# A change to a kernel

A Trainium2 kernel in raw Bass. Each change is traced through the code before it is run; then its result is given, and at the end why.

## The inputs

From the reference program:

~~~python
kernel_name = 'mk_seq_postln_d1_jaxref_r4_c2d5fe'
~~~

The reference program's inputs, by name, type and shape:

~~~text
L0_attn_x: float32 [16, 512, 256]
L0_attn_Wq: float32 [256, 256]
L0_attn_Wk: float32 [256, 256]
L0_attn_Wv: float32 [256, 256]
L0_attn_Wo: float32 [256, 256]
L0_ffn_k0: bool [512, 1024]
L0_ffn_k1: bool [1024, 1024]
L0_ffn_k2: bool [1024, 256]
L0_ffn_s0: float32 []
L0_ffn_s1: float32 []
L0_ffn_s2: float32 []
~~~

## The kernel

This version passes the check below. Parts that the changes do not touch are left out, as marked.

~~~python
from contextlib import ExitStack
import numpy as np
import concourse.bass as bass
from concourse import mybir
from concourse.alu_op_type import AluOpType as ALU
# ... lines 6 to 11 stand in the diff
H = 16
DH = D // H
C = T // P
G = D // P
PAIRS = P // (2 * DH)
F = 1024
FT = F // P
PHI_EPS = 1e-6
LN_EPS = 1e-5
CLAMP = 18.0
X_SCALE = 2.0 ** 11
# ... lines 23 to 37 stand in the diff
    ctx = ExitStack()
    with ctx:
        def sb(name, shape, dt=F32):
            return ctx.enter_context(nc.sbuf_tensor(name, shape, dt))
        def sem(name):
            return ctx.enter_context(nc.semaphore(name))
        def tally(name, per):
            return Tally(sem(name), per)
# ... lines 46 to 57 stand in the diff
        s_raw = sb("s_raw", [P, 3])
        s_neg = sb("s_neg", [P, 3])
# ... lines 60 to 63 left out
        out_scale = sb("out_scale", [P, 2])
        phi_eps = sb("phi_eps", [P, 1])
        consts = sb("consts", [P, 2])
        xt_sb = sb("xt_sb", [P, G, T])
        x_sb = sb("x_sb", [P, C, D])
# ... lines 69 to 83 stand in the diff
        mv1 = sb("mv1", [P, C, 2])
        rs1 = sb("rs1", [P, C, 2])
        x1 = sb("x1", [P, C, D])
        x1h = sb("x1h", [P, C, D], F16)
        x1l = sb("x1l", [P, C, D], F16)
        x1_keep = sb("x1_keep", [P, C, D])
# ... lines 90 to 100 stand in the diff
        att_ps = [bank("att_ps0"), bank("att_ps1")]
        s_ps = [bank("s_ps0"), bank("s_ps1")]
        h1_ps = ffn_ps + s_ps
        num_ps = bank("num_ps")
        kv_ps = bank("kv_ps")
        num_v = num_ps[:, 0:G * P].rearrange("p (g t) -> p g t", g=G)
        kv_v = kv_ps[:, 0:G * P].rearrange("p (g t) -> p g t", g=G)
        wk_in, wq_in, wvo_in = sem("wk_in"), sem("wq_in"), sem("wvo_in")
        const_in, k0_in, k1_in, k2_in = sem("const_in"), sem("k0_in"), sem("k1_in"), sem("k2_in")
        scal = sem("scal")
        lnc_ready = sem("lnc_ready")
        zeroed = sem("zeroed")
        w0_ready, w12_ready = sem("w0_ready"), sem("w12_ready")
        xt_in = tally("xt_in", 16)
        x_in = [tally(f"x_in{c}", 16) for c in range(C)]
        y_out = [tally(f"y_out{c}", 16) for c in range(C)]
        att_full = tally("att_full", ATT_JOBS)
        clamped = tally("clamped", 4)
        exped = tally("exped", 4)
# ... lines 120 to 131 stand in the diff
        den_ready = tally("den_ready", G)
        rden_ready = tally("rden_ready", C)
        attn_ready = tally("attn_ready", C)
        ln1_sum = tally("ln1_sum", C)
        ln1_step = tally("ln1_step", 2 * C)
# ... lines 137 to 141 left out
        x1_kept = tally("x1_kept", 1)
        x1t_ready = [tally(f"x1t_ready{i}", 1) for i in range(2)]
        high_ready = tally("high_ready", 2 * FT)
        low_ready = tally("low_ready", 2 * FT)
        ln2_sum = tally("ln2_sum", C)
# ... lines 147 to 157 stand in the diff
                sp.wait_ge(att_full.sem, att_full.at(b - 1, 6))
                load_x(b)
                for c in range(C):
                    sp.wait_ge(ln1_sum.sem, ln1_sum.at(b - 1, c + 1))
                    load_rows(b, c)
            def store(f):
                for c in range(C):
                    sp.wait_ge(y_ready.sem, y_ready.at(f, c + 1))
                    sp.dma_start(out_rows[f, :, c, :], y[:, c, :]).then_inc(y_out[c].sem, 16)
            sp.dma_start(wk[:], wk_t.rearrange("(g p) n -> p g n", p=P)).then_inc(wk_in, 16)
            load_x(0)
            sp.dma_start(wq[:], wq_t.rearrange("(g p) n -> p g n", p=P)).then_inc(wq_in, 16)
            sp.dma_start(wv[:], wv_t.rearrange("(g p) n -> p g n", p=P)).then_inc(wvo_in, 16)
# ... lines 171 to 183 stand in the diff
                sp.wait_ge(y_out[c].sem, y_out[c].at(B, 16))
        @block.tensor
        def _(pe):
            def att_bank(b, n, first=False):
                if n >= 12:
                    pe.wait_ge(ln1_sum.sem, ln1_sum.at(b, n - 11))
                elif n >= 10:
# ... lines 191 to 200 stand in the diff
            def hidden1_bank(f, m):
# ... lines 202 to 208 stand in the diff
            def ffn_bank(f, n):
                if n >= 4 + 2 * FT:
                    pe.wait_ge(ln2_sum.sem, ln2_sum.at(f, C + n - 3 - 2 * FT))
                elif n >= 4 + FT:
                    pe.wait_ge(low_ready.sem, low_ready.at(f, n - 3))
                elif n >= 2 + FT:
                    pe.wait_ge(low_ready.sem, low_ready.at(f, n - 5))
# ... lines 216 to 229 stand in the diff
                        mm = pe.matmul(ps[:, i * D:(i + 1) * D], xt_sb[:, d, c * P:(c + 1) * P], wv[:, d, :],
                                       start=(d == 0), stop=(d == G - 1))
                mm.then_inc(att_full.sem, 1)
            def transpose_k(b, n, chunks):
                ps = att_bank(b, n)
                pe.wait_ge(feat.sem, feat.at(b, 2))
                for i, c in enumerate(chunks):
                    for g in range(G):
# ... lines 238 to 260 stand in the diff
                    for g in range(G):
# ... lines 262 to 275 stand in the diff
                if c < C - 1:
                    pe.wait_ge(kt_ready.sem, kt_ready.at(b, c + 1))
                    for g in range(G):
                        v = vpad[:, c, g * PAIRS:(g + 1) * PAIRS, :].rearrange(
                            "p a (q e) -> p a q e", e=DH)[:, :, 0:4:3, :]
                        mm = pe.matmul(kv_v[:, g, :], k_tok[:, c, g * P:(g + 1) * P], v,
                                       start=(c == 0 and g == 0), stop=True, skip_group_check=True)
                    mm.then_inc(kv_full.sem, 1)
            def project_out(b, c):
                ps = att_bank(b, 10 + c)
                pe.wait_ge(attn_ready.sem, attn_ready.at(b, c + 1))
                for g in range(G):
                    mm = pe.matmul(ps[:, 0:D], attn[:, g, :], wo[:, g, :],
                                   start=(g == 0), stop=(g == G - 1))
                mm.then_inc(att_full.sem, 1)
            def transpose_x1(f, half):
                ps = ffn_bank(f, half)[:].bitcast(F16).rearrange("p (c h g t) -> p c h g t", c=2, h=2, g=G)
                pe.wait_ge(x1l_ready.sem, x1l_ready.at(f, 2 * half + 2))
                for i in range(2):
                    for h, part in enumerate((x1h, x1l)):
                        for g in range(G):
                            mm = pe.transpose(ps[:, i, h, g, :],
                                              part[:, 2 * half + i, g * P:(g + 1) * P], ident16[:])
                mm.then_inc(ffn_full.sem, 1)
            def hidden1(f, m):
                ps = hidden1_bank(f, m)
# ... lines 302 to 304 left out
                for d in range(G):
                    for h in range(2):
# ... lines 307 to 323 stand in the diff
                for d in range(FT):
                    if c == 0:
                        pe.wait_ge(low_ready.sem, low_ready.at(f, FT + d + 1))
                    for h in range(2):
                        mm = pe.matmul(ps[:, 0:D], h2[:, h, d, c * P:(c + 1) * P], w2[:, d, :],
                                       start=(d == 0 and h == 0), stop=(d == FT - 1 and h == 1))
                mm.then_inc(ffn_full.sem, 1)
            def step(b, f):
# ... lines 332 to 398 stand in the diff
            pe.wait_ge(w12_ready, 2 * FT)
            with pe.Fori(0, B - 1) as f:
                step(f + 1, f)
            step(None, B - 1)
        @block.scalar
        def _(act):
            def exp_log(b, n):
                s = soft[:, n % 2, :]
                act.wait_ge(clamped.sem, clamped.at(b, n + 1))
# ... lines 408 to 415 stand in the diff
                    of = att_ps[half][:, i * D:(i + 1) * D].rearrange("p (a q e) -> p a q e", q=2, e=DH)
                    act.activation(to, of, ACT.Copy).then_inc(v_ready.sem, 1)
            def keep_k(b, n, chunks):
                act.wait_ge(att_full.sem, att_full.at(b, n + 1))
                for i, c in enumerate(chunks):
                    act.activation(k_tok[:, c, :], att_ps[n % 2][:, i * D:(i + 1) * D],
                                   ACT.Copy).then_inc(kt_ready.sem, 1)
            def denominator(b, g):
                act.wait_ge(att_full.sem, att_full.at(b, 9 + g))
                act.activation(den[:, g, :], att_ps[g][:], ACT.Identity, bias=phi_eps[:]).then_inc(den_ready.sem, 1)
            def high_x1(b, c):
                act.wait_ge(x1_ready.sem, x1_ready.at(b, c + 1))
                act.activation(x1h[:, c, :], x1[:, c, :], ACT.Copy, scale=X_SCALE).then_inc(x1h_ready.sem, 1)
            def keep_x1(f):
                act.wait_ge(x1_ready.sem, x1_ready.at(f, C))
                act.wait_ge(ln2_sum.sem, ln2_sum.at(f, C))
                act.activation(x1_keep[:], x1[:], ACT.Copy).then_inc(x1_kept.sem, 1)
            def keep_x1t(f):
                act.wait_ge(ffn_full.sem, ffn_full.at(f, 1))
                act.activation(x1t[:, :, :, 0:2 * P].rearrange("p h g (c t) -> p c (h g) t", c=2),
                               ffn_ps[0][:].bitcast(F16).rearrange("p (c h t) -> p c h t", c=2, h=2 * G),
                               ACT.Copy).then_inc(x1t_ready[0].sem, 1)
            def high(f, layer, m):
                n = layer * FT + m
                act.wait_ge(ffn_full.sem, ffn_full.at(f, 2 + n + 1))
                to, of = ((h1, h1_ps[m % 4]), (h2, ffn_ps[m % 2]))[layer]
                act.activation(to[:, 0, m, :], of[:], ACT.Relu).then_inc(high_ready.sem, 1)
# ... lines 443 to 492 stand in the diff
                act.wait_ge(k2_in, 16)
                for d in range(FT):
                    act.activation(w1[:, d, :], k1_raw[:, d, :], ACT.Identity, bias=c1[:, 1:2],
                                   scale=c1[:, 0:1]).then_inc(w12_ready, 1)
# ... lines 497 to 503 stand in the diff
            act.dma_start(s_raw[:], s_in).then_inc(const_in, 16)
            act.sem_inc(x1_kept.sem, 1)
            act.sem_inc(ln2_sum.sem, C)
            for c in range(C):
                act.sem_inc(y_out[c].sem, 16)
# ... lines 509 to 511 left out
            with act.Fori(0, B - 1) as f:
                step(f + 1, f)
            step(None, B - 1)
# ... lines 515 to 521 stand in the diff
                dve.wait_ge(logged.sem, logged.at(b, n + 1))
                to = (kf, qf)[n // 2][:, n % 2, :]
                dve.scalar_tensor_tensor(out=to, in0=soft[:, n % 2, :], scalar=PHI_EPS,
                                         in1=att_ps[n % 2][:], op0=ALU.add, op1=ALU.max).then_inc(feat.sem, 1)
# ... lines 526 to 545 stand in the diff
                                  ALU.mult).then_inc(kv_ready.sem, 1)
            def statistics(b, c, r, st, mv, step_):
                dve.bn_stats(st[:, 0:6], r[:, c, :]).then_inc(step_.sem, 1)
                dve.wait_ge(step_.sem, step_.at(b, 2 * c + 1))
                dve.tensor_copy(st[:, 6:7], st[:, 0:1])
                dve.bn_aggr(mv[:, c, :], st[:, 0:6]).then_inc(step_.sem, 1)
            def norm1(b, c):
                n = 10 + c
                dve.wait_ge(att_full.sem, att_full.at(b, n + 1))
# ... lines 555 to 559 left out
            def normalise1(b, c):
                dve.wait_ge(ln1_stat.sem, ln1_stat.at(b, 2 * c + 2))
                dve.wait_ge(x1_kept.sem, x1_kept.at(b, 1))
                dve.tensor_scalar(x1[:, c, :], r1[:, c, :], mv1[:, c, 0:1], rs1[:, c, 1:2], ALU.subtract,
# ... lines 564 to 571 stand in the diff
                dve.scalar_tensor_tensor(out=x1l[:, c, :], in0=x1[:, c, :], scalar=X_SCALE,
                                         in1=x1h[:, c, :], op0=ALU.mult,
                                         op1=ALU.subtract).then_inc(x1l_ready.sem, 1)
# ... lines 575 to 579 left out
            def low(f, layer, m):
                n = layer * FT + m
                to, of = ((h1, h1_ps[m % 4]), (h2, ffn_ps[m % 2]))[layer]
                dve.wait_ge(high_ready.sem, high_ready.at(f, n + 1))
                dve.scalar_tensor_tensor(out=to[:, 1, m, :], in0=of[:], scalar=0.0,
                                         in1=to[:, 0, m, :], op0=ALU.max,
                                         op1=ALU.subtract).then_inc(low_ready.sem, 1)
            def norm2(f, c):
# ... lines 588 to 675 stand in the diff
                for g in range(G):
                    dve.tensor_tensor(w0[:, g, :], k0_raw[:, g, :], k0_raw[:, G + g, :],
                                      ALU.subtract).then_inc(scal, 1)
                dve.wait_ge(scal, 10)
                for g in range(G):
                    dve.tensor_scalar(w0[:, g, :], w0[:, g, :], c0[:], None, ALU.mult).then_inc(w0_ready, 1)
            dve.sem_inc(s_done.sem, 2)
            dve.memset(phi_eps[:], PHI_EPS).then_inc(scal, 1)
            dve.memset(vpad[:], 0.0).then_inc(zeroed, 1)
            dve.wait_ge(const_in, CONST_IN)
            dve.tensor_scalar(s_neg[:], s_raw[:], 0.0, None, ALU.is_lt).then_inc(scal, 1)
            dve.wait_ge(scal, 2)
            dve.scalar_tensor_tensor(out=s_sign[:], in0=s_raw[:], scalar=0.0, in1=s_neg[:], op0=ALU.is_gt,
                                     op1=ALU.subtract).then_inc(scal, 1)
            dve.wait_ge(scal, 3)
            dve.tensor_tensor(s_abs[:], s_raw[:], s_sign[:], ALU.mult).then_inc(scal, 1)
            dve.tensor_scalar(c1[:, 0:1], s_sign[:, 1:2], 2 * H2_SCALE / H1_SCALE, None,
                              ALU.mult).then_inc(scal, 1)
            dve.tensor_scalar(c1[:, 1:2], s_sign[:, 1:2], -H2_SCALE / H1_SCALE, None,
                              ALU.mult).then_inc(scal, 1)
            dve.tensor_scalar(c0[:], s_sign[:, 0:1], 2 * H1_SCALE / X_SCALE, None, ALU.mult).then_inc(scal, 1)
            dve.tensor_copy(ident16[:], ident[:]).then_inc(scal, 1)
            dve.wait_ge(scal, 4)
            dve.tensor_scalar(out_scale[:, 0:1], s_abs[:, 0:1], s_abs[:, 1:2], 4.0 / H2_SCALE, ALU.mult,
                              ALU.mult).then_inc(w0_ready, 1)
            dve.wait_ge(w0_ready, 1)
            dve.tensor_scalar(out_scale[:, 1:2], out_scale[:, 0:1], s_raw[:, 2:3], None,
                              ALU.mult).then_inc(w0_ready, 1)
            step(0, None, first_weights)
            with dve.Fori(0, B - 1) as f:
                step(f + 1, f)
# ... lines 707 to 721 stand in the diff
                pool.wait_ge(stat.sem, stat.at(b, 2 * c + 1))
                pool.tensor_tensor(rs[:, c, 1:2], rs[:, c, 0:1], consts[:, 1:2], ALU.pow).then_inc(stat.sem, 1)
# ... lines 724 to 743 stand in the diff
            pool.wait_ge(const_in, CONST_IN)
            step(0, None)
            with pool.Fori(0, B - 1) as f:
                step(f + 1, f)
            step(None, B - 1)
def kernel(L0_attn_x, L0_attn_Wq, L0_attn_Wk, L0_attn_Wv, L0_attn_Wo, L0_ffn_k0, L0_ffn_k1, L0_ffn_k2,
# ... lines 750 to 754 left out
    arrays = {
# ... lines 756 to 761 left out
        "k0": np.ascontiguousarray(L0_ffn_k0),
        "k1": np.ascontiguousarray(L0_ffn_k1),
        "k2": np.ascontiguousarray(L0_ffn_k2),
        "s": np.ascontiguousarray(np.broadcast_to(
# ... lines 766 to 772 stand in the diff
    ins = [nc.dram_tensor(f"{n}_dram", a.shape, mybir.dt.from_np(a.dtype), kind="ExternalInput").ap()
           for n, a in arrays.items()]
    out = nc.dram_tensor("out_dram", (B, T, D), F32, kind="ExternalOutput").ap()
    layer_kernel(nc, *ins, out)
    r = run_bass_kernel_spmd(nc, [{f"{n}_dram": a for n, a in arrays.items()}], core_ids=[0])
    return r.results[0]["out_dram"]
~~~

## The check

Each version is built for the chip and then run in the instruction-level simulator with its race detector on. The run must end, and the outputs must be finite and agree with the reference within bounds. A version can fail by a data race, a semaphore race, a deadlock, NaN or inf, wrong values, a read of memory that it has not written, or a refusal by the build. The simulator fills memory that was never written with NaN and refuses most reads of bytes that still belong to an earlier tile.

## Change 1, to the kernel above

~~~diff
--- before.py
+++ after.py
@@ -6,6 +6,7 @@
 ACT = mybir.ActivationFunctionType
 F32 = mybir.dt.float32
 F16 = mybir.dt.float16
+F32R = mybir.dt.float32r
 U8 = mybir.dt.uint8
 P = 128
 B, T, D = 16, 512, 256
@@ -23,15 +24,16 @@
 H1_SCALE = 2.0 ** 6
 H2_SCALE = 2.0 ** -4
 ATT_JOBS = 14
+COMBOS = 4
+STACK_IN = 16 * 3 * PAIRS * COMBOS
 FFN_JOBS = 22
-CONST_IN = 5 * 16
+CONST_IN = 4 * 16
 class Tally:
     def __init__(self, sem, per_sequence):
         self.sem, self.per = sem, per_sequence
     def at(self, b, n):
         return b * self.per + n
-def layer_kernel(nc, x, x_t, wq_t, wk_t, wv_t, wo_t, k0, k1, k2, s_in, causal_in, blocks_in, parity_in,
-                 ident_in, out):
+def layer_kernel(nc, x, x_t, wq_t, wk_t, wv_t, wo_t, k0, k1, k2, s_in, causal_in, blocks_in, ident_in, out):
     x_rows = x.rearrange("b (c p) d -> b p c d", p=P)
     out_rows = out.rearrange("b (c p) d -> b p c d", p=P)
     xt_rows = x_t.rearrange("b (g p) t -> b p g t", p=P)
@@ -46,12 +48,8 @@
         wq, wk, wv, wo = (sb(n, [P, G, D]) for n in ("wq", "wk", "wv", "wo"))
         causal = sb("causal", [P, P])
         blocks = sb("blocks", [P, P])
-        parity = sb("parity", [P, 2])
         ident = sb("ident", [P, P])
         ident16 = sb("ident16", [P, P], F16)
-        k0_raw = sb("k0_raw", [P, 2 * G, F], U8)
-        k1_raw = sb("k1_raw", [P, FT, F], U8)
-        k2_raw = sb("k2_raw", [P, FT, D], U8)
         w0 = sb("w0", [P, G, F], F16)
         w1 = sb("w1", [P, FT, F], F16)
         w2 = sb("w2", [P, FT, D], F16)
@@ -69,15 +67,16 @@
         soft = sb("soft", [P, 2, T])
         qf = sb("qf", [P, G, T])
         kf = sb("kf", [P, G, T])
-        q_par = sb("q_par", [P, 2, G, T])
+        k_parts = sb("k_parts", [P, 2, G, T], F32R)
+        q_parts = sb("q_parts", [P, 2, G, T], F32R)
+        k_stack = sb("k_stack", [P, G, PAIRS, T], F32R)
+        q_stack = sb("q_stack", [P, G, PAIRS, 2, T], F32R)
         zc = sb("zc", [P, G, T])
-        qz = sb("qz", [P, G, T])
         vpad = sb("vpad", [P, C, H // 2, 4 * DH])
         k_tok = sb("k_tok", [P, C - 1, D])
-        s_sb = sb("s_sb", [P, PAIRS, 2 * G, P])
+        s_sb = sb("s_sb", [P, 4, 4, P])
         kv_sb = sb("kv_sb", [P, G, P])
         den = sb("den", [P, G, T])
-        rden = sb("rden", [P, G, T])
         attn = sb("attn", [P, G, P])
         r1 = sb("r1", [P, C, D])
         st1 = sb("st1", [P, 7])
@@ -90,11 +89,14 @@
         x1t = sb("x1t", [P, 2, G, T], F16)
         h1 = sb("h1", [P, 2, FT, T], F16)
         h2 = sb("h2", [P, 2, FT, T], F16)
-        r2 = sb("r2", [P, C, D])
+        raw = h2[:].bitcast(U8).rearrange("p h m t -> p (h m t)")
+        k0_raw = raw[:, 0:2 * G * F].rearrange("p (g n) -> p g n", n=F)
+        k1_raw = raw[:, 2 * G * F:(2 * G + FT) * F].rearrange("p (g n) -> p g n", n=F)
+        k2_raw = raw[:, (2 * G + FT) * F:(2 * G + FT) * F + FT * D].rearrange("p (g n) -> p g n", n=D)
+        y = sb("y", [P, C, D])
         st2 = sb("st2", [P, 7])
         mv2 = sb("mv2", [P, C, 2])
         rs2 = sb("rs2", [P, C, 2])
-        y = sb("y", [P, C, D])
         def bank(name):
             return ctx.enter_context(nc.psum_tensor(name, [P, 512], F32))
         ffn_ps = [bank("ffn_ps0"), bank("ffn_ps1")]
@@ -120,12 +122,14 @@
         logged = tally("logged", 4)
         feat = tally("feat", 4)
         scanned = tally("scanned", G)
-        q_split = tally("q_split", G)
+        high_part = tally("high_part", 2 * G)
+        low_part = tally("low_part", 2 * G)
+        stack_in = [tally(f"stack_in{g}", STACK_IN) for g in range(G)]
         qz_ready = tally("qz_ready", G)
         v_ready = tally("v_ready", C)
         kt_ready = tally("kt_ready", C - 1)
-        s_full = tally("s_full", C * PAIRS)
-        s_done = tally("s_done", C * PAIRS)
+        s_full = tally("s_full", 4 * C)
+        s_done = tally("s_done", 4 * C)
         num_full = tally("num_full", C)
         kv_full = tally("kv_full", C - 1)
         kv_ready = tally("kv_ready", C - 1)
@@ -147,11 +151,27 @@
         ln2_step = tally("ln2_step", 2 * C)
         ln2_stat = tally("ln2_stat", 2 * C)
         y_ready = tally("y_ready", C)
+        print("SBUF left", nc.sbuf_bytes_remaining)
         block = ctx.enter_context(nc.Block())
         @block.sync
         def _(sp):
             def load_x(b):
                 sp.dma_start(xt_sb[:], xt_rows[b]).then_inc(xt_in.sem, 16)
+            def stack(b):
+                for of_q in range(2):
+                    for g in range(G):
+                        sp.wait_ge(high_part.sem, high_part.at(b, 2 * of_q + g + 1))
+                        sp.wait_ge(low_part.sem, low_part.at(b, 2 * of_q + g + 1))
+                        for i, a in ((i, a) for i in range(COMBOS) for a in range(PAIRS)):
+                            to, of = 2 * DH * i, 2 * DH * a
+                            if not of_q:
+                                sp.dma_start(k_stack[to:to + 2 * DH, g, a, :].bitcast(F32),
+                                             k_parts[of:of + 2 * DH, i % 2, g, :].bitcast(F32)).then_inc(stack_in[g].sem, 16)
+                                continue
+                            for par in range(2):
+                                head = slice(of + DH * par, of + DH * (par + 1))
+                                sp.dma_start(q_stack[to + DH * par:to + DH * (par + 1), g, a, par, :].bitcast(F32),
+                                             q_parts[head, i // 2, g, :].bitcast(F32)).then_inc(stack_in[g].sem, 16)
             def load_rows(b, c):
                 sp.dma_start(x_sb[:, c, :], x_rows[b, :, c, :]).then_inc(x_in[c].sem, 16)
             def reload(b):
@@ -171,13 +191,17 @@
             sp.dma_start(wo[:], wo_t.rearrange("(g p) n -> p g n", p=P)).then_inc(wvo_in, 16)
             for c in range(C):
                 load_rows(0, c)
-            sp.dma_start(k0_raw[:], k0.rearrange("(g p) n -> p g n", p=P)).then_inc(k0_in, 16)
-            sp.dma_start(k1_raw[:], k1.rearrange("(g p) n -> p g n", p=P)).then_inc(k1_in, 16)
-            sp.dma_start(k2_raw[:], k2.rearrange("(g p) n -> p g n", p=P)).then_inc(k2_in, 16)
+            sp.dma_start(k0_raw, k0.rearrange("(g p) n -> p g n", p=P)).then_inc(k0_in, 16)
+            sp.dma_start(k1_raw, k1.rearrange("(g p) n -> p g n", p=P)).then_inc(k1_in, 16)
+            sp.dma_start(k2_raw, k2.rearrange("(g p) n -> p g n", p=P)).then_inc(k2_in, 16)
+            sp.wait_ge(zeroed, 2)
+            stack(0)
             reload(1)
             with sp.Fori(0, B - 2) as f:
+                stack(f + 1)
                 reload(f + 2)
                 store(f)
+            stack(B - 1)
             store(B - 2)
             store(B - 1)
             for c in range(C):
@@ -191,10 +215,10 @@
                     pe.wait_ge(den_ready.sem, den_ready.at(b, n - 9))
                 elif n >= 8:
                     pe.wait_ge(kt_ready.sem, kt_ready.at(b, n - 6))
-                elif n >= 4:
-                    pe.wait_ge(feat.sem, feat.at(b, n - 3))
+                elif n >= 6:
+                    pe.wait_ge(v_ready.sem, v_ready.at(b, 2 * (n - 5)))
                 elif n >= 2:
-                    pe.wait_ge(v_ready.sem, v_ready.at(b, 2 * (n - 1)))
+                    pe.wait_ge(feat.sem, feat.at(b, n - 1))
                 elif not first:
                     pe.wait_ge(ln1_sum.sem, ln1_sum.at(b - 1, C - 1 + n))
                 return att_ps[n % 2]
@@ -202,7 +226,7 @@
                 if m < 2:
                     pe.wait_ge(x1t_ready[m].sem, x1t_ready[m].at(f, 1))
                 elif m < 4:
-                    pe.wait_ge(s_done.sem, s_done.at(f, C * PAIRS + 2))
+                    pe.wait_ge(s_done.sem, s_done.at(f, 4 * C + 2))
                 else:
                     pe.wait_ge(low_ready.sem, low_ready.at(f, m - 3))
                 return h1_ps[m % 4]
@@ -216,14 +240,14 @@
                 else:
                     pe.wait_ge(ln2_sum.sem, ln2_sum.at(f, C - 1 + n))
                 return ffn_ps[n % 2]
-            def project(b, n, w, g):
-                ps = att_bank(b, n)
+            def project(b, n, w, g, first=False):
+                ps = att_bank(b, n, first)
                 for d in range(G):
                     mm = pe.matmul(ps[:], w[:, d, g * P:(g + 1) * P], xt_sb[:, d, :],
                                    start=(d == 0), stop=(d == G - 1))
                 mm.then_inc(att_full.sem, 1)
-            def project_v(b, half, first):
-                ps = att_bank(b, half, first)
+            def project_v(b, half):
+                ps = att_bank(b, 4 + half)
                 for i in range(2):
                     c = 2 * half + i
                     for d in range(G):
@@ -238,23 +262,25 @@
                         mm = pe.transpose(ps[:, i * D + g * P:i * D + (g + 1) * P],
                                           kf[:, g, c * P:(c + 1) * P], ident[:])
                 mm.then_inc(att_full.sem, 1)
-            def scores(b, f, c, a):
-                n = c * PAIRS + a
+            def scores(b, f, c, job):
+                n = c * 4 + job
                 if n >= 2:
                     pe.wait_ge(s_done.sem, s_done.at(b, n + 1))
                 elif f is not None:
                     pe.wait_ge(low_ready.sem, low_ready.at(f, FT - 1 + n))
-                pe.wait_ge(q_split.sem, q_split.at(b, G))
-                ps = s_ps[a % 2]
-                rows = slice(2 * DH * a, 2 * DH * (a + 1))
-                for g in range(G):
-                    mm = pe.matmul(ps[:, g * 2 * P:(g + 1) * 2 * P], kf[rows, g, c * P:(c + 1) * P],
-                                   q_par[rows, :, g, c * P:(c + 1) * P], start=True, stop=True)
+                g = job // 2
+                if c == 0:
+                    pe.wait_ge(stack_in[g].sem, stack_in[g].at(b, STACK_IN))
+                for i in range(2):
+                    a = 2 * (job % 2) + i
+                    mm = pe.matmul(s_ps[job % 2][:, i * 2 * P:(i + 1) * 2 * P],
+                                   k_stack[:, g, a, c * P:(c + 1) * P],
+                                   q_stack[:, g, a, :, c * P:(c + 1) * P], start=True, stop=True)
                 mm.then_inc(s_full.sem, 1)
             def denominator(b, n, g):
                 ps = att_bank(b, n)
                 pe.wait_ge(qz_ready.sem, qz_ready.at(b, g + 1))
-                pe.matmul(ps[:], blocks[:], qz[:, g, :], start=True, stop=True).then_inc(att_full.sem, 1)
+                pe.matmul(ps[:], blocks[:], zc[:, g, :], start=True, stop=True).then_inc(att_full.sem, 1)
             def weigh(b, c):
                 if c > 0:
                     pe.wait_ge(kv_ready.sem, kv_ready.at(b, c))
@@ -262,14 +288,14 @@
                         pe.matmul(num_v[:, g, :], kv_sb[:, g, :], qf[:, g, c * P:(c + 1) * P],
                                   start=(g == 0), stop=False, skip_group_check=True)
                 pe.wait_ge(v_ready.sem, v_ready.at(b, c + 1))
-                pe.wait_ge(s_done.sem, s_done.at(b, (c + 1) * PAIRS + 2))
+                pe.wait_ge(s_done.sem, s_done.at(b, 4 * (c + 1) + 2))
                 for g in range(G):
                     for par in range(2):
                         for a in range(PAIRS):
                             pair = g * PAIRS + a
                             mm = pe.matmul(num_v[2 * DH * a:2 * DH * (a + 1), g, :],
                                            vpad[:, c, pair, par * 2 * DH:(par + 1) * 2 * DH],
-                                           s_sb[:, a, 2 * g + par, :],
+                                           s_sb[:, 2 * g + a // 2, 2 * (a % 2) + par, :],
                                            start=(c == 0 and g == 0 and par == 0), stop=(par == 1),
                                            skip_group_check=True)
                 mm.then_inc(num_full.sem, 1)
@@ -307,17 +333,17 @@
                         mm = pe.matmul(ps[:], w0[:, d, m * P:(m + 1) * P], x1t[:, h, d, :],
                                        start=(d == 0 and h == 0), stop=(d == G - 1 and h == 1))
                 mm.then_inc(ffn_full.sem, 1)
-            def hidden2(f, m, part=None):
+            def hidden2(f, m, start=0, stop=FT):
                 ps = ffn_ps[m % 2]
-                if part != 1:
+                if start == 0:
                     ffn_bank(f, 2 + FT + m)
-                for d in range(FT) if part is None else range(part * FT // 2, (part + 1) * FT // 2):
+                for d in range(start, stop):
                     if m == 0:
                         pe.wait_ge(low_ready.sem, low_ready.at(f, d + 1))
                     for h in range(2):
                         mm = pe.matmul(ps[:], w1[:, d, m * P:(m + 1) * P], h1[:, h, d, :],
                                        start=(d == 0 and h == 0), stop=(d == FT - 1 and h == 1))
-                if part != 0:
+                if stop == FT:
                     mm.then_inc(ffn_full.sem, 1)
             def ffn_out(f, c):
                 ps = ffn_bank(f, 2 + 2 * FT + c)
@@ -332,67 +358,76 @@
                 att, ffn = b is not None, f is not None
                 if att:
                     pe.wait_ge(xt_in.sem, xt_in.at(b, 16))
-                    project_v(b, 0, not ffn)
-                    project_v(b, 1, not ffn)
+                    project(b, 0, wk, 0, not ffn)
                 if ffn:
                     transpose_x1(f, 0)
                     transpose_x1(f, 1)
                 if att:
-                    project(b, 2, wk, 0)
+                    project(b, 1, wk, 1, not ffn)
                 if ffn:
                     hidden1(f, 0)
                 if att:
-                    project(b, 3, wk, 1)
+                    project(b, 2, wq, 0)
                 if ffn:
                     hidden1(f, 1)
                     hidden1(f, 2)
                 if att:
-                    project(b, 4, wq, 0)
+                    project(b, 3, wq, 1)
                 if ffn:
                     hidden1(f, 3)
+                if att:
+                    project_v(b, 0)
+                if ffn:
                     hidden1(f, 4)
-                if att:
-                    project(b, 5, wq, 1)
-                if ffn:
                     hidden1(f, 5)
                 if att:
-                    transpose_k(b, 6, (0, 1))
+                    project_v(b, 1)
                 if ffn:
                     hidden1(f, 6)
                     hidden1(f, 7)
-                if att:
+                    hidden2(f, 0)
+                if att:
+                    transpose_k(b, 6, (0, 1))
                     transpose_k(b, 7, (2,))
                 if ffn:
-                    hidden2(f, 0)
+                    hidden2(f, 1)
+                if att:
+                    denominator(b, 8, 0)
+                    denominator(b, 9, 1)
+                if ffn:
+                    hidden2(f, 2)
+                    hidden2(f, 3)
+                if att:
+                    scores(b, f, 0, 0)
+                    scores(b, f, 0, 1)
                 for c in range(C):
-                    last = c == C - 1
-                    if att:
-                        scores(b, f, c, 0)
-                        scores(b, f, c, 1)
                     if ffn:
-                        hidden2(f, 1 + 2 * c)
-                    if att and c == 0:
-                        denominator(b, 8, 0)
-                        denominator(b, 9, 1)
+                        hidden2(f, 4 + c, 0, 3)
                     if att:
                         scores(b, f, c, 2)
                         scores(b, f, c, 3)
                     if ffn:
-                        ffn_out(f, 0) if last else hidden2(f, 2 + 2 * c, 0)
+                        hidden2(f, 4 + c, 3, 6)
                     if att:
                         weigh(b, c)
+                        if c < C - 1:
+                            scores(b, f, c + 1, 0)
+                            scores(b, f, c + 1, 1)
                     if ffn:
-                        ffn_out(f, 1) if last else hidden2(f, 2 + 2 * c, 1)
+                        hidden2(f, 4 + c, 6, FT)
+                    if ffn and c == C - 1:
+                        ffn_out(f, 0)
                     if att:
                         project_out(b, c)
                 if ffn:
+                    ffn_out(f, 1)
                     ffn_out(f, 2)
                     ffn_out(f, 3)
+            pe.wait_ge(wvo_in, 32)
             pe.wait_ge(wk_in, 16)
             pe.wait_ge(wq_in, 16)
-            pe.wait_ge(wvo_in, 32)
             pe.wait_ge(const_in, CONST_IN)
-            pe.wait_ge(zeroed, 1)
+            pe.wait_ge(zeroed, 2)
             step(0, None)
             pe.wait_ge(scal, 8)
             pe.wait_ge(w0_ready, 2 + G)
@@ -408,8 +443,12 @@
                 act.activation(s, s, ACT.Exp).then_inc(exped.sem, 1)
                 act.wait_ge(exped.sem, exped.at(b, n + 1))
                 act.activation(s, s, ACT.Ln, bias=1.0).then_inc(logged.sem, 1)
+            def high_features(b, n):
+                act.wait_ge(feat.sem, feat.at(b, n + 1))
+                to, of = ((k_parts, kf), (q_parts, qf))[n // 2]
+                act.activation(to[:, 0, n % 2, :], of[:, n % 2, :], ACT.Copy).then_inc(high_part.sem, 1)
             def pad_v(b, half):
-                act.wait_ge(att_full.sem, att_full.at(b, half + 1))
+                act.wait_ge(att_full.sem, att_full.at(b, 4 + half + 1))
                 for i in range(2):
                     c = 2 * half + i
                     to = vpad[:, c, :, :].rearrange("p a (q e) -> p a q e", e=DH)[:, :, 0:4:3, :]
@@ -443,50 +482,57 @@
             def step(b, f, prepare=lambda: None):
                 att, ffn = b is not None, f is not None
                 if att:
-                    pad_v(b, 0)
-                    pad_v(b, 1)
+                    exp_log(b, 0)
                 if ffn:
                     keep_x1t(f)
-                    keep_x1(f)
-                if att:
-                    exp_log(b, 0)
+                if att:
+                    exp_log(b, 1)
+                    high_features(b, 0)
                 if ffn:
                     high(f, 0, 0)
                 if att:
-                    exp_log(b, 1)
+                    exp_log(b, 2)
+                    high_features(b, 1)
                 if ffn:
                     high(f, 0, 1)
                     high(f, 0, 2)
                 if att:
-                    exp_log(b, 2)
+                    exp_log(b, 3)
+                    high_features(b, 2)
                 if ffn:
                     high(f, 0, 3)
+                if att:
+                    high_features(b, 3)
+                    pad_v(b, 0)
+                if ffn:
                     high(f, 0, 4)
-                if att:
-                    exp_log(b, 3)
-                if ffn:
                     high(f, 0, 5)
                 if att:
-                    keep_k(b, 6, (0, 1))
+                    pad_v(b, 1)
                 if ffn:
                     high(f, 0, 6)
                     high(f, 0, 7)
-                if att:
+                    keep_x1(f)
+                    high(f, 1, 0)
+                if att:
+                    keep_k(b, 6, (0, 1))
                     keep_k(b, 7, (2,))
+                if ffn:
+                    high(f, 1, 1)
+                if att:
+                    denominator(b, 0)
+                    denominator(b, 1)
+                if ffn:
+                    high(f, 1, 2)
+                    high(f, 1, 3)
                 prepare()
-                if ffn:
-                    high(f, 1, 0)
                 for c in range(C):
-                    last = c == C - 1
+                    if att and c > 0:
+                        high_x1(b, c - 1)
                     if ffn:
-                        high(f, 1, 1 + 2 * c)
-                    if att and c == 0:
-                        denominator(b, 0)
-                        denominator(b, 1)
-                    if ffn and not last:
-                        high(f, 1, 2 + 2 * c)
-                    if att:
-                        high_x1(b, c)
+                        high(f, 1, 4 + c)
+                if att:
+                    high_x1(b, C - 1)
             def signs():
                 act.wait_ge(scal, 6)
                 act.wait_ge(k1_in, 16)
@@ -497,7 +543,6 @@
                 for d in range(FT):
                     act.activation(w2[:, d, :], k2_raw[:, d, :], ACT.Copy, bias=-1.0,
                                    scale=2.0).then_inc(w12_ready, 1)
-            act.dma_start(parity[:], parity_in).then_inc(const_in, 16)
             act.dma_start(causal[:], causal_in).then_inc(const_in, 16)
             act.dma_start(blocks[:], blocks_in).then_inc(const_in, 16)
             act.dma_start(ident[:], ident_in).then_inc(const_in, 16)
@@ -515,7 +560,7 @@
         @block.vector
         def _(dve):
             def clamp(b, n):
-                dve.wait_ge(att_full.sem, att_full.at(b, 2 + n + 1))
+                dve.wait_ge(att_full.sem, att_full.at(b, n + 1))
                 dve.tensor_scalar(soft[:, n % 2, :], att_ps[n % 2][:], CLAMP, None,
                                   ALU.min).then_inc(clamped.sem, 1)
             def features(b, n):
@@ -526,20 +571,20 @@
             def prefix(b, g):
                 dve.tensor_tensor_scan(out=zc[:, g, :], data0=kf[:, g, :], data1=kf[:, g, :], initial=0.0,
                                        op0=ALU.add, op1=ALU.bypass).then_inc(scanned.sem, 1)
-            def mask_scores(b, c, a):
-                n = c * PAIRS + a
+            def mask_scores(b, c, job):
+                n = c * 4 + job
                 dve.wait_ge(s_full.sem, s_full.at(b, n + 1))
-                dve.tensor_tensor(s_sb[:, a, :, :], s_ps[a % 2][:].rearrange("p (h t) -> p h t", t=P),
-                                  causal[:].unsqueeze(1).to_broadcast([P, 2 * G, P]),
+                dve.tensor_tensor(s_sb[:, job, :, :], s_ps[job % 2][:].rearrange("p (h t) -> p h t", t=P),
+                                  causal[:].unsqueeze(1).to_broadcast([P, 4, P]),
                                   ALU.mult).then_inc(s_done.sem, 1)
             def invert(b, c):
                 dve.wait_ge(den_ready.sem, den_ready.at(b, G))
-                dve.reciprocal(rden[:, :, c * P:(c + 1) * P],
+                dve.reciprocal(den[:, :, c * P:(c + 1) * P],
                                den[:, :, c * P:(c + 1) * P]).then_inc(rden_ready.sem, 1)
             def divide(b, c):
                 dve.wait_ge(rden_ready.sem, rden_ready.at(b, c + 1))
                 dve.wait_ge(num_full.sem, num_full.at(b, c + 1))
-                dve.tensor_tensor(attn[:], num_v, rden[:, :, c * P:(c + 1) * P], ALU.mult).then_inc(attn_ready.sem, 1)
+                dve.tensor_tensor(attn[:], num_v, den[:, :, c * P:(c + 1) * P], ALU.mult).then_inc(attn_ready.sem, 1)
             def keep_state(b, c):
                 dve.wait_ge(kv_full.sem, kv_full.at(b, c + 1))
                 dve.tensor_tensor(kv_sb[:], kv_v, blocks[:].unsqueeze(1).to_broadcast([P, G, P]),
@@ -564,8 +609,7 @@
                                   ALU.mult).then_inc(x1_ready.sem, 1)
             def normalise2(f, c):
                 dve.wait_ge(ln2_stat.sem, ln2_stat.at(f, 2 * c + 2))
-                dve.wait_ge(y_out[c].sem, y_out[c].at(f, 16))
-                dve.tensor_scalar(y[:, c, :], r2[:, c, :], mv2[:, c, 0:1], rs2[:, c, 1:2], ALU.subtract,
+                dve.tensor_scalar(y[:, c, :], y[:, c, :], mv2[:, c, 0:1], rs2[:, c, 1:2], ALU.subtract,
                                   ALU.mult).then_inc(y_ready.sem, 1)
             def low_x1(b, c):
                 dve.wait_ge(x1h_ready.sem, x1h_ready.at(b, c + 1))
@@ -588,88 +632,92 @@
                 n = c
                 dve.wait_ge(ffn_full.sem, ffn_full.at(f, 2 + 2 * FT + c + 1))
                 dve.wait_ge(x1_kept.sem, x1_kept.at(f, 2))
-                dve.scalar_tensor_tensor(out=r2[:, c, :], in0=ffn_ps[n % 2][:, 0:D], scalar=out_scale[:, 1:2],
+                dve.wait_ge(y_out[c].sem, y_out[c].at(f, 16))
+                dve.scalar_tensor_tensor(out=y[:, c, :], in0=ffn_ps[n % 2][:, 0:D], scalar=out_scale[:, 1:2],
                                          in1=x1_keep[:, c, :], op0=ALU.mult,
                                          op1=ALU.add).then_inc(ln2_sum.sem, 1)
                 dve.wait_ge(ln2_sum.sem, ln2_sum.at(f, C + c + 1))
-                statistics(f, c, r2, st2, mv2, ln2_step)
+                statistics(f, c, y, st2, mv2, ln2_step)
             def step(b, f, prepare=lambda: None):
                 att, ffn = b is not None, f is not None
+                if att:
+                    clamp(b, 0)
                 if ffn:
                     keep_x1t(f)
-                if att:
-                    clamp(b, 0)
-                if ffn:
-                    low(f, 0, 0)
                 if att:
                     features(b, 0)
                     clamp(b, 1)
+                    prefix(b, 0)
+                if ffn:
+                    low(f, 0, 0)
+                if att:
+                    features(b, 1)
+                    clamp(b, 2)
                 if ffn:
                     low(f, 0, 1)
                 if att:
-                    features(b, 1)
+                    features(b, 2)
                 if ffn:
                     low(f, 0, 2)
-                if att:
-                    clamp(b, 2)
-                    prefix(b, 0)
-                if ffn:
-                    low(f, 0, 3)
-                if att:
-                    features(b, 2)
-                if ffn:
-                    low(f, 0, 4)
                 if att:
                     clamp(b, 3)
                     prefix(b, 1)
                 if ffn:
-                    low(f, 0, 5)
+                    low(f, 0, 3)
                 if att:
                     features(b, 3)
                 if ffn:
-                    low(f, 0, 6)
-                    low(f, 0, 7)
+                    for m in range(4, FT):
+                        low(f, 0, m)
                     low(f, 1, 0)
+                    low(f, 1, 1)
                 prepare()
+                if att:
+                    invert(b, 0)
+                    invert(b, 1)
+                if ffn:
+                    low(f, 1, 2)
+                if att:
+                    invert(b, 2)
+                    invert(b, 3)
+                if ffn:
+                    low(f, 1, 3)
+                if att:
+                    mask_scores(b, 0, 0)
+                    mask_scores(b, 0, 1)
                 for c in range(C):
                     last = c == C - 1
                     if att:
-                        mask_scores(b, c, 0)
+                        mask_scores(b, c, 2)
                         if c > 0:
                             normalise1(b, c - 1)
-                        mask_scores(b, c, 1)
+                        mask_scores(b, c, 3)
                         if c > 0:
                             low_x1(b, c - 1)
+                        divide(b, c)
+                        if not last:
+                            keep_state(b, c)
+                            mask_scores(b, c + 1, 0)
+                            mask_scores(b, c + 1, 1)
                     if ffn:
-                        low(f, 1, 1 + 2 * c)
-                    if att:
-                        mask_scores(b, c, 2)
-                        mask_scores(b, c, 3)
-                        invert(b, c)
+                        low(f, 1, 4 + c)
                     if ffn and last:
                         norm2(f, 0)
                     if att:
-                        divide(b, c)
-                        if not last:
-                            keep_state(b, c)
-                    if ffn and last:
-                        norm2(f, 1)
-                        normalise2(f, 0)
-                    if ffn and not last:
-                        low(f, 1, 2 + 2 * c)
-                    if att:
                         norm1(b, c)
                 if ffn:
+                    norm2(f, 1)
+                if att:
+                    normalise1(b, C - 1)
+                if ffn:
+                    normalise2(f, 0)
+                if att:
+                    low_x1(b, C - 1)
+                if ffn:
+                    norm2(f, 2)
                     normalise2(f, 1)
-                    norm2(f, 2)
-                if att:
-                    normalise1(b, C - 1)
-                if ffn:
                     norm2(f, 3)
                     normalise2(f, 2)
-                if att:
-                    low_x1(b, C - 1)
-                if ffn:
                     normalise2(f, 3)
             def first_weights():
                 dve.wait_ge(k0_in, 16)
@@ -707,15 +755,15 @@
             step(None, B - 1)
         @block.gpsimd
         def _(pool):
-            def split_q(b, g):
-                pool.wait_ge(feat.sem, feat.at(b, 3 + g))
-                for par in range(2):
-                    op = pool.tensor_tensor(q_par[:, par, g, :], qf[:, g, :],
-                                            parity[:, par:par + 1].to_broadcast([P, T]), ALU.mult)
-                op.then_inc(q_split.sem, 1)
+            def low_features(b, n):
+                pool.wait_ge(high_part.sem, high_part.at(b, n + 1))
+                to, of = ((k_parts, kf), (q_parts, qf))[n // 2]
+                g = n % 2
+                pool.tensor_tensor(to[:, 1, g, :], of[:, g, :], to[:, 0, g, :].bitcast(F32),
+                                   ALU.subtract).then_inc(low_part.sem, 1)
             def times_prefix(b, g):
                 pool.wait_ge(scanned.sem, scanned.at(b, g + 1))
-                pool.tensor_tensor(qz[:, g, :], qf[:, g, :], zc[:, g, :], ALU.mult).then_inc(qz_ready.sem, 1)
+                pool.tensor_tensor(zc[:, g, :], qf[:, g, :], zc[:, g, :], ALU.mult).then_inc(qz_ready.sem, 1)
             def inverse_std(b, c, mv, rs, step_, stat):
                 pool.wait_ge(step_.sem, step_.at(b, 2 * c + 2))
                 pool.tensor_tensor(rs[:, c, 0:1], mv[:, c, 1:2], consts[:, 0:1], ALU.add).then_inc(stat.sem, 1)
@@ -724,20 +772,20 @@
             def step(b, f):
                 att, ffn = b is not None, f is not None
                 if att:
-                    split_q(b, 0)
+                    for n in range(2 * G):
+                        low_features(b, n)
                     times_prefix(b, 0)
-                    split_q(b, 1)
                     times_prefix(b, 1)
                     for c in range(C - 1):
                         inverse_std(b, c, mv1, rs1, ln1_step, ln1_stat)
                 if ffn:
                     inverse_std(f, 0, mv2, rs2, ln2_step, ln2_stat)
-                    inverse_std(f, 1, mv2, rs2, ln2_step, ln2_stat)
                 if att:
                     inverse_std(b, C - 1, mv1, rs1, ln1_step, ln1_stat)
                 if ffn:
-                    inverse_std(f, 2, mv2, rs2, ln2_step, ln2_stat)
-                    inverse_std(f, 3, mv2, rs2, ln2_step, ln2_stat)
+                    for c in range(1, C):
+                        inverse_std(f, c, mv2, rs2, ln2_step, ln2_stat)
+            pool.memset(q_stack[:].bitcast(F32), 0.0).then_inc(zeroed, 1)
             pool.memset(consts[:, 0:1], LN_EPS)
             pool.memset(consts[:, 1:2], -0.5).then_inc(lnc_ready, 1)
             pool.wait_ge(lnc_ready, 1)
@@ -766,7 +814,6 @@
             np.stack([np.asarray(L0_ffn_s0), np.asarray(L0_ffn_s1), np.asarray(L0_ffn_s2)])[None, :], (P, 3))),
         "causal": (p[:, None] <= p[None, :]).astype(np.float32),
         "blocks": (p[:, None] // DH == p[None, :] // DH).astype(np.float32),
-        "parity": (p[:, None] // DH % 2 == np.arange(2)[None, :]).astype(np.float32),
         "ident": np.eye(P, dtype=np.float32),
     }
     nc = bacc.Bacc("TRN2", target_bir_lowering=False, num_devices=1)
~~~

### Trace

1. Inventory of the diff, in its order.
 - Constants: `F32R`, `COMBOS = 4`, `STACK_IN`, and `CONST_IN` down from 5*16 to 4*16. The `parity` input is gone.
 - Buffers: the raw weights become views of `h2`. `q_par`, `qz`, `rden` and `r2` go. `k_parts`, `q_parts`, `k_stack` and `q_stack` come. `s_sb` changes its indexing.
 - Semaphores: `high_part`, `low_part` and `stack_in[g]` replace `q_split`.
 - SP: `stack(b)` is added before the reloads.
 - PE: attention jobs are renumbered (0-3 K/Q, 4-5 V), `scores` reads the stacks, and `hidden2` is cut in three.
 - ACT: `high_features` is added; `pad_v` and `keep_x1` move.
 - DVE: `invert` and `normalise2` work in place, and `step` is reordered, with `prefix(b, 0)` moved up.
 - Pool: `low_features` and an in-place `times_prefix`; a `q_stack` memset increments `zeroed`.

2. Constants. The remaining const loads are causal, blocks, ident and s_raw: 4*16 = 64 = `CONST_IN`. `PAIRS` = 128/32 = 4, so `STACK_IN` = 16*3*4*4 = 768. Per g, `stack` issues 16 K copies and 16*2 Q copies: 48*16 = 768. Closed.

3. Space, in bytes per partition.
 - xt and x 8192; wq to wo 8192; causal, blocks, ident, ident16 1792; w0, w1, w2 24576: 42752.
 - soft, qf, kf 12288; parts 16384; stacks 49152; zc 4096: 124672.
 - vpad 8192, k_tok 3072, s_sb 8192, kv_sb 1024, den 4096, attn 1024: 150272.
 - r1, x1, x1h with x1l, x1_keep, x1t 20480; h1 and h2 32768; y 4096: 207616.
 - The printed small tensors add a few hundred bytes; lines 60 to 63 are left out. The Trainium skill's SBUF page gives about 208 KiB (212992) usable. It fits on the printed lines.

4. Are the raw views safe inside `h2`? `h2` has 2*8*512*2 = 16384 bytes; the views end at 4096+8192+2048 = 14336. The first overwrite is `high(0, 1, 0)`, which follows PE's waits on `w0_ready` and `w12_ready` through `ffn_full`. The conversions have finished by then.

5. Operands. Stack DMAs bitcast both ends to F32, so no cast occurs on the SP queue. K combos use `i % 2`, Q combos `i // 2`: all four high/low products over 128 rows. Q rows of the other head hold the Pool memset's zeros, and SP waits `zeroed` 2 before `stack(0)`. Whether the builder demands a float32r producer for each byte of a float32r matmul operand, the Trainium skill does not say.

6. Does `stack(b)` overwrite stacks that PE still reads? Before `stack(1)`, `reload(1)` waits `ln1_sum.at(0, 1..4)`, which follows all four `project_out(0, c)` and so the scores before them on PE. In the loop, `reload(f + 2)` does the same for f+1 before the next `stack`. At f = 13, `reload(15)` precedes `stack(B - 1)`. `high_features(b, 0)` overwriting `k_parts` follows scores(b-1), which waited for all 768. Closed.

7. Attention banks. Job 2 waits feat 1, job 3 feat 2, job 4 feat 3, job 5 feat 4; job 6 waits v_ready 2, job 7 v_ready 4; jobs 8 and 9 wait kt_ready 2 and 3. Each covers the last reader of bank n%2. Jobs 0 and 1 wait `ln1_sum.at(b - 1, 3)` and `4`, covering jobs 12 and 13. No collision here.

8. Score banks. With `s_done` preloaded by 2, n = 2 waits 3, so mask 0 has finished; n = 15 waits 16, so masks to 13 have. Output columns `i*256 + par*128` become `s_sb[:, job, 2*i + par]`; `weigh` reads job 2g + a//2 and slot 2(a%2) + par, the same entry. `mask_scores(b, c + 1, 0)` follows `divide(b, c)`, whose `num_full` wait covers `weigh(b, c)`. Sound.

9. `zc` in place: the next `prefix(b, 0)` comes after `clamp(b, 0)` saw `att_full` of `project(b, 0)`, which is behind the old denominator on PE. `den` in place: `divide` waits `rden_ready`. `y` in place: `norm2` now waits `y_out[c].at(f, 16)` before its write, and `normalise2` waits `ln2_stat`, behind `bn_stats`. All ordered.

10. Waits around the loops. DVE `low(f, 0, 0)` needs ACT `high(f, 0, 0)`, behind `high_features(b, 0)`, which needs feat 1, already issued. ACT `exp_log(b, 3)` needs `clamp(b, 3)`, behind `low(f, 0, 2)`, whose `high` precedes it. `norm2(f, 0)` needs `ffn_out(f, 0)`, ahead of `project_out(b, 3)`. `store(f)` on SP needs nothing later on SP. No cycle appears.

11. Does the moved `prefix(b, 0)` still see finished features? `features(b, 0)` writes `kf[:, 0, :]` on DVE and increments `feat`. `prefix` reads `data0=kf[:, g, :]` with no wait of its own. New order: `features(b, 0)`, `clamp(b, 1)`, `prefix(b, 0)`. The one wait between them is `att_full.at(b, 2)`, met by PE job 1. Job 1's `att_bank` waits only `ln1_sum.at(b - 1, 4)`, or nothing at b = 0, so job 1 may finish before `features(b, 0)`.

12. Before the change, `prefix(b, 0)` stood after `clamp(b, 2)`, which waited on job 4; job 4's bank wait was `feat.at(b, 1)`. That carried the completion of `features(b, 0)` back through PE. In the new numbering job 2 carries it, reaching DVE at `clamp(b, 2)`, which now comes after `prefix(b, 0)`. `prefix(b, 1)` still follows `clamp(b, 3)` and job 3, which waited feat 2. So g = 0 alone loses its edge.

13. Does DVE queue order suffice? The Trainium skill's VectorE page says the drain does not make a same-engine read-after-write safe. It also reports that one intervening op removed the stale read as measured, and `clamp(b, 1)` intervenes. That is an observation on silicon, not a semaphore edge. The kernel itself waits on DVE's own increments with operations between, as in `dve.wait_ge(scal, 4)` after the c1, c0 and ident16 writes. A detector ordering by semaphores finds no edge, on every schedule, first at b = 0.

14. Weighing. Most of the change closes: stacks by `stack_in`, banks by the new waits, space by the sum. The open fault is the unordered write of `kf[:, 0, :]` by `features(b, 0)` and its read by `prefix(b, 0)`, in the first step. The doubts are the float32r rule at build and whether one intervening op counts as order. The forecast is a data race reported on `kf`.

Verdict before the run: it fails with a data race (chance of passing: 22 in 100).

### Result

The version failed with a data race.

~~~text
RaceCondition: Single-core race (core 0)
READ(kf) without proper synchronization with prior op WRITE(kf) which is DVE instruction #13, but this READ is only synchronized with DVE instructions through #12.
Prior Instruction I-1869 : DVE TensorScalarPtr wait:S[logged]>=1 out=[dt.float32@kf_set:[[1024, 128], [1, 512]]] in=[dt.float32@soft_set:[[1024, 128], [1, 512]], 0.000001, dt.float32@att_ps0_set:[[512, 128], [1, 512]]] op0=AluOpType.add reverse0=False op1=AluOpType.max reverse1=False apply_transpose=False is_tensor_scalar_addr=False is_scalar_tensor_tensor=True is_tensor_tensor_scan=False negate_second_output=False  update:S[feat]++1
Current Instruction I-1872 : DVE TensorScalarPtr out=[dt.float32@zc_set:[[1024, 128], [1, 512]]] in=[dt.float32@kf_set:[[1024, 128], [1, 512]], 0, dt.float32@kf_set:[[1024, 128], [1, 512]]] op0=AluOpType.add reverse0=False op1=AluOpType.bypass reverse1=False apply_transpose=False is_tensor_scalar_addr=False is_scalar_tensor_tensor=True is_tensor_tensor_scan=True negate_second_output=False  update:S[scanned]++1
~~~

## Trying a fix

Step 11 found it: I-1869, waiting for `logged` 1, is `features(0, 0)`, DVE instruction #13 writing `kf[:, 0, :]`; I-1872 is `prefix(0, 0)`, synchronized only through #12. A wait inside `prefix` on `feat` supplies the edge for either group.

~~~diff
--- before.py
+++ after.py
@@ -570,4 +570,5 @@
                                          in1=att_ps[n % 2][:], op0=ALU.add, op1=ALU.max).then_inc(feat.sem, 1)
             def prefix(b, g):
+                dve.wait_ge(feat.sem, feat.at(b, g + 1))
                 dve.tensor_tensor_scan(out=zc[:, g, :], data0=kf[:, g, :], data1=kf[:, g, :], initial=0.0,
                                        op0=ALU.add, op1=ALU.bypass).then_inc(scanned.sem, 1)
~~~

The count `feat.at(b, g + 1)` is reached by `features(b, g)`, which precedes `prefix(b, g)` on DVE in both calls, so the scan is ordered after its input and the wait adds no cycle. No semaphore count or buffer changes. What remains is a fault that the early stop hid: a later in-place write, the stacks across the loop, or the float32r products' accuracy. The recounted waits close, so passing is likely. Chance of passing: 83 in 100.

The patched version passed the check.

The run confirms that the added `feat` wait closes the reported race and that the check finds no second fault behind it; the patched version was not run on a chip. It is a cure: the scan waits for its own writer's increment. For g = 1 it repeats an order already given through job 3. No line of the change is given up. Moving `prefix(b, 0)` back behind `clamp(b, 2)` would also restore the edge, but would undo that move.

## Why change 1 failed

The message gives the deciding rule: a DVE read of `kf` needs a synchronised edge to the earlier DVE write, and queue order alone is not one. Before the change PE's job 4 carried that edge to `clamp(b, 2)`, ahead of the scan. The VectorE page agrees that the drain gives none, yet reports that one intervening DVE op removed the stale read as measured; `clamp(b, 1)` is such an op, so harm on a chip is unclear.

The trace in hindsight. The forecast of the trace was right. Steps 11 and 12 decided it, and both hold: they follow the one remaining wait back to its source and show which job's news arrives too late.

The recounts agree: 48*16 = 768, 207616 bytes for the listed tensors, and 14336 of 16384 bytes of `h2`.

Step 3 left lines 60 to 63 open and step 5 the float32r rule. The patched version, which differs by one wait, shows that the build accepts both. Step 13's doubt is settled for the checker alone: the intervening `clamp(b, 1)` does not count as an order.

To carry over. When a reorder or job renumbering moves a VectorE read closer to the VectorE write that feeds it, follow each wait left between them back and see whether it reaches the increment of that write or of a later VectorE instruction; an order that came through another engine's later job may now arrive after the read.
